# A parallel transformer layer: layernorm, grouped-query attention, gated feed-forward and residual

A Trainium2 kernel in raw Bass, and a series of changes to it. Each change is traced through the code, then its result is given.

The kernel normalizes the input, projects it with sign weights and scales, runs grouped-query attention with a row-maximum shift, and adds attention, feed-forward and the residual into `ffn[i]`, tile by tile. Each engine has its own program, and PE, DVE and Scalar walk ordered step lists, then 32 attention steps per pair of key-value groups, and a `tail` list shared by PE, DVE and SP closes the kernel. Down projections of tiles 0 to 3 fill PE time during the last 16 attention steps, and the other four run in the tail beside the output projections. Attention numerators and sums go through `o_scratch` and come back in five units listed in `NORM`, normalized in `y` with reciprocals broadcast into `ga`. Counting semaphores such as `down_ready`, `normed`, `o_split`, `att_ready` and `out_ready` order every hand-over of an SBUF buffer or PSUM bank.

## The inputs

The reference program's inputs, by name, type and shape:

~~~text
L0_attn_hidden_states: float32 [1, 1024, 512]
L0_attn_q_weight: float32 [512, 512]
L0_attn_q_scale: float32 [512]
L0_attn_k_weight: float32 [128, 512]
L0_attn_k_scale: float32 [128]
L0_attn_v_weight: float32 [128, 512]
L0_attn_v_scale: float32 [128]
L0_attn_o_weight: float32 [512, 512]
L0_attn_o_scale: float32 [512]
L0_ffn_gate_t: int32 [1792, 512]
L0_ffn_up_t: int32 [1792, 512]
L0_ffn_down_t: int32 [512, 1792]
L0_ffn_gate_s: float32 [1792]
L0_ffn_up_s: float32 [1792]
L0_ffn_down_s: float32 [512]
~~~

## The kernel

This version passes the check below. Parts that the changes do not touch are left out, as marked.

~~~python
from contextlib import ExitStack
import concourse.bass as bass
from concourse import mybir
F32 = mybir.dt.float32
F16 = mybir.dt.float16
I32 = mybir.dt.int32
U8 = mybir.dt.uint8
ALU = mybir.AluOpType
ACT = mybir.ActivationFunctionType
AX = mybir.AxisListType
RMAX = bass.bass_isa.ReduceOp.max
P = 128
D = 16
EPS = 1e-5
SMALL = 1e-8
HUGE = 1e6
VTOP = 16384.0
TINY = 1e-30
EXPONENT = 0x7F800000
POW_MIN, POW_MAX = 2.0 ** -126, 2.0 ** 126
Q_GAIN = 16.0
LIFT = 16384.0
def layer_kernel(nc, x, wq, wk, wv, wo, sq, sk, sv, so, gate, up, down, sg, su, sd, out,
                 q_scratch, k_scratch, o_scratch, r_scratch):
    T, H = x.shape
    HC = H // P
    TT = T // P
    HALF = T // 2
    NH, NKV = wq.shape[1] // D, wk.shape[1] // D
    KV = NKV * D
    REP = NH // NKV
    FT = gate.shape[0]
    QT = NH * D // P
    HPT = P // D
    TERMS = 3
    KROWS = TERMS * D
    SROWS = KROWS + 2
    HI = P // 2
    LN = TT // 2
    UNITS = REP * HALF // P
    NQKV = (NH + 2 * NKV) * D
    SCALE = float(D) ** -0.5
    NG = NKV
    NP = NG // 2
    STEPS = 2 * TT
    FU = 2 * FT
    assert KV == P and HC * P == H and QT * P == NH * D and TT % 4 == 0
    K_, V_ = "k", "v"
    PROJ = [K_, 0, V_] + list(range(1, QT))
# ... lines 50 to 52 left out
    dve_order = ("S0 Z0 F0 g0 Z1 G0 Z2 X0 Z3 g1 G1 F1 E2 X1 F2 S1 g2 F3 G2 F4 V2 g3 F5 G3 F6 X3 g4 F7 G4 "
                 "F8 X4 g5 F9 G5 F10 A0 X5 A1 F11 A2 A3 F12 A4 A5 F13 A6 A7 F14 A8 A9 F15 A10 A11 F16 A12 "
                 "A13 F17 A14 A15 F18 A16 F19 A17 A18 F20 A19 A20 F21 A21 A22 F22 A23 A24 F23 A25 A26 "
                 "F24 A27 A28 F25 A29 A30 F26 A31 F27 ")
    act_order = ("F0 E0 W0 E1 X0 F1 X1 F2 E3 F3 F4 V2 E4 F5 F6 X3 E5 F7 F8 X4 F9 F10 X5 F11 F12 F13 F14 "
                 "F15 F16 F17 F18 T0 F19 F20 F21 F22 F23 F24 F25 F26 F27 ")
    def steps_of(order):
        return [(step[0], int(step[1:])) for step in order.split()]
    pe_order, dve_order, act_order = steps_of(pe_order), steps_of(dve_order), steps_of(act_order)
    T_AT = [n for kind, n in pe_order[:pe_order.index(("T", 0))] if kind == "F"][-1]
    assert T_AT % 2 == 0 and len(PROJ) == 6
    assert pe_order.index(("T", 0)) > pe_order.index(("A", UNITS - 1))
    for order in (pe_order, dve_order):
        assert [n for kind, n in order if kind == "F"] == list(range(FU))
        assert [n for kind, n in order if kind == "A"] == list(range(2 * UNITS))
    assert [n for kind, n in act_order if kind == "F"] == list(range(FU))
    VY = PROJ.index(V_) % 2
    V_AT = [n for kind, n in dve_order[:dve_order.index(("V", PROJ.index(V_)))] if kind == "F"][-2]
    WF_BUFS = 4
    NORM = [(t, 0, T) for t in range(QT - 1)] + [(QT - 1, 0, HALF), (QT - 1, HALF, HALF)]
    NU = len(NORM)
    O_INVERT, O_NORM, O_SPLIT = [15, 19, 23, 27], [17, 21, 25, 29], [18, 22, 26, 30]
    FILL = 4
    FILLS = [(i, f, part) for i in range(FILL) for f in range(FT) for part in range(2)]
    D_OUT = [20, 24, 28]
    tail = "O0 C0 O1 C1 O2 C2 O3 D4 D5 O4 O5 D6 O6 D7 O7"
    tail = [(step[0], int(step[1:])) for step in tail.split()]
    T_STEP = 1
    BLOCK = TT * REP
    ROUND = [0, 2, 1, 3]
    def key_tile(r, j):
        return (j + (TT // 2) * (r >= REP // 2)) % TT
    def entry(j, i):
        e = j * REP + i
        e += j > T_STEP
        return e
    def score_bank(e):
        return 4 + e % 3
    T_ENTRY = (T_STEP + 1) * REP
    assert (BLOCK + 1) % 3 == 0
    def exps_before(e):
        return e - 2 if e - 3 < T_ENTRY else max(e - 3, T_ENTRY)
    def at(gp, s):
        gp = gp + s // (2 * STEPS)
        s = s % (2 * STEPS)
        return gp, s // STEPS, s % STEPS // TT, s % TT
    with ExitStack() as ctx:
        def sb(name, shape, dt):
            return ctx.enter_context(nc.sbuf_tensor(name, shape, dt))
        def sem(name):
            return ctx.enter_context(nc.semaphore(name))
        ps = ctx.enter_context(nc.psum_tensor("ps", [P, 8, 512], F32))
        def bank_pair(r):
            return ps[:, 2 * r:2 * r + 2, :].rearrange("p b n -> p (b n)")
        ident = sb("ident", [P, P], F32)
        ones = sb("ones", [P, P], F32)
# ... lines 109 to 268 left out
        def normalize_io(eng, u):
            t, c0, n = NORM[u]
            for hf in range((c0 + n) // HALF):
                eng.wait_ge(osb_free[hf], 16 * (2 * t + 3))
            heads = o_scratch.rearrange("(h z d) n -> h z d n", z=2, d=D)[t * HPT:(t + 1) * HPT]
            eng.dma_start(rsum[:, u, 0:n // D],
                          heads[:, 1, 0, c0:c0 + n].rearrange("h (b n) -> h b n", b=D)).then_inc(sums_loaded[u], 16)
            if t >= 2:
                eng.wait_ge(o_split, t - 1)
            eng.dma_start(y[:, t % 2, c0:c0 + n], heads[:, 0, :, c0:c0 + n]).then_inc(num_loaded[u], 16)
            eng.wait_ge(rsum_ready, u + 1)
            rec = r_scratch[t * HPT:(t + 1) * HPT, c0:c0 + n]
            eng.dma_start(rec.rearrange("h (b n) -> h b n", b=D), rsum[:, u, 0:n // D]).then_inc(rsum_stored[u], 16)
            eng.wait_ge(rsum_stored[u], 16)
            if t >= 1:
                eng.wait_ge(normed, t)
            eng.dma_start(ga[:, c0:c0 + n], rec.unsqueeze(1).to_broadcast([HPT, D, n])).then_inc(rec_loaded[u], 16)
        def rescale(n):
            return k_down[:, 0:1] if PROJ[n] == K_ else q_up[:, PROJ[n]:PROJ[n] + 1]
# ... lines 288 to 290 left out
        def _(sp):
            def load_queries(g, par, hf):
                src = q_scratch[bass.ds(g * REP, REP), :, :, hf * HALF:(hf + 1) * HALF]
                for low in (0, HI):
                    sp.dma_start(qst[low:low + KROWS, par, hf],
                                 src.rearrange("h t d n -> (t d) h n")).then_inc(q_loaded[par][hf], 16)
            def load_keys(buf, loaded, g, par):
                src = k_scratch[bass.ds(g, 1)].rearrange("g t d n -> (g t d) n")
                for b in range(2):
                    sp.dma_start(buf[b * HI:b * HI + KROWS, par, :],
                                 src[:, b * HALF:(b + 1) * HALF]).then_inc(loaded[par], 16)
            def load_shift(v, par, hf):
                sp.wait_ge(shift_ready, v + 1)
                for low in (0, HI):
                    for part in range(2):
                        row = low + KROWS + part
                        dst = qst[row:row + 1, par, hf].rearrange("p h n -> p (h n)")
                        sp.dma_start(dst, shp[:, hf, part, :]).then_inc(shift_loaded[par][hf], 16)
            def load_weights(w_, c0, loaded):
                sp.dma_start(wt[:, :, c0:c0 + w_.shape[1]], w_.rearrange("(c p) o -> p c o", p=P)).then_inc(loaded, 16)
            sp.sem_inc(rows_free, 2)
            sp.sem_inc(scores_free, 3)
# ... lines 313 to 316 left out
            for i in range(TT):
                sp.dma_start(xin[:, i, :], x_v[i]).then_inc(x_loaded[i], 16)
            load_weights(wk, NH * D, wk_loaded)
            load_weights(wq, 0, wq_loaded)
            load_weights(wv, NH * D + KV, wv_loaded)
            sp.dma_start(wot[:, :, :], wo.rearrange("(c p) o -> p c o", p=P)).then_inc(wo_loaded, 16)
            splits = 0
            for what in PROJ:
                if what == V_:
                    continue
                splits += 1
                sp.wait_ge(split_done, splits)
                if what == K_:
                    for term, part in enumerate([0, 0, 1]):
                        sp.dma_start(k_scratch[:, term], parts[:, 0, part, :]).then_inc(parts_stored[0], 16)
                    sp.wait_ge(parts_stored[0], 16 * TERMS)
                    sp.wait_ge(kones_ready, 2)
                    for par in range(2):
                        load_keys(kA, kA_loaded, par, par)
                        load_keys(kB, kB_loaded, par, par)
                else:
                    for term, part in enumerate([0, 1, 0]):
                        sp.dma_start(q_scratch[what * HPT:(what + 1) * HPT, term],
                                     parts[:, (splits - 1) % 2, part, :]).then_inc(parts_stored[(splits - 1) % 2], 16)
                    if what == 0:
                        sp.wait_ge(mag_ready, 2)
                        sp.wait_ge(parts_stored[1], 16 * TERMS)
                        for g in range(2):
                            for hf in range(2):
                                load_queries(g, g, hf)
            sp.wait_ge(parts_stored[0], 16 * TERMS * ((QT + 2) // 2))
            sp.wait_ge(parts_stored[1], 16 * TERMS * ((QT + 1) // 2))
            load_shift(0, 0, 0)
            def half_ended(gp, s, last):
# ... lines 351 to 353 left out
                if not last:
                    sp.wait_ge(scores_ready, (v + 1) * REP * TT)
                    load_queries(g + 2, par, hf)
                    if hf == 0:
                        sp.wait_ge(rows_ready, (g + 1) * 2 * UNITS)
                        load_keys(kA, kA_loaded, g + 2, par)
                    else:
                        load_keys(kB, kB_loaded, g + 2, par)
                if not last or par == 0:
                    load_shift(v + 2, 1 - par, hf)
                sp.wait_ge(pv_free, v + 3)
                sp.dma_start(o_scratch[bass.ds(g * (REP * 2 * D), REP * 2 * D), hf * HALF:(hf + 1) * HALF],
                             osb[:, hf, :]).then_inc(osb_free[hf], 16)
            load_shift(1, 0, 1)
            for gp in range(NP - 1):
                for s in range(TT, 2 * STEPS + 1, TT):
                    half_ended(gp, s, False)
            for s in range(TT, 2 * STEPS + 1, TT):
                half_ended(NP - 1, s, True)
                if s >= STEPS + TT:
                    normalize_io(sp, QT - 1 + (s - STEPS - TT) // TT)
            for kind, i in tail:
                if kind == "O":
                    sp.wait_ge(out_ready, i + 1)
                    sp.dma_start(out.rearrange("(i p) h -> i p h", p=P)[i], ffn[i]).then_inc(out_stored, 16)
            sp.wait_ge(out_stored, 16 * TT)
        @block.gpsimd
        def _(pool):
            def add_residual(i):
                pool.wait_ge(ff_ready, i + 1)
                pool.wait_ge(res_loaded[i % 3], 16 * (i // 3 + 1))
                nc.gpsimd.tensor_tensor(ffn[i], ffn[i], res[:, i % 3, :], ALU.add).then_inc(res_added, 1)
            def load_ffn(f):
                pool.dma_start(wf[:, f % WF_BUFS, 0, :], gate[f]).then_inc(wf_loaded[f % WF_BUFS], 16)
                pool.dma_start(wf[:, f % WF_BUFS, 1, :], up[f]).then_inc(wf_loaded[f % WF_BUFS], 16)
            nc.gpsimd.memset(ident[:, :], 0.0).then_inc(pool_step, 1)
            pool.wait_ge(pool_step, 1)
            nc.gpsimd.affine_select(out=ident[:, :], in_=ident[:, :], compare_op=ALU.not_equal, fill=1.0, base=0,
                                    pattern=[[-1, P]], channel_multiplier=1).then_inc(consts_ready, 1)
            nc.gpsimd.memset(ones[:, :], 1.0).then_inc(consts_ready, 1)
            load_ffn(0)
            nc.gpsimd.memset(pick[:, :, :], 0.0).then_inc(pool_step, 1)
            nc.gpsimd.memset(own[:, :], 1.0).then_inc(pool_step, 1)
            pool.wait_ge(pool_step, 3)
            nc.gpsimd.affine_select(out=pick[:, :, :], in_=pick[:, :, :], compare_op=ALU.not_equal, fill=1.0, base=0,
                                    pattern=[[-D, 2 * QT], [0, REP], [-1, D]],
                                    channel_multiplier=1).then_inc(pick_ready, 1)
            nc.gpsimd.affine_select(out=own[:, :], in_=own[:, :], compare_op=ALU.is_ge, fill=0.0, base=0,
                                    pattern=[[-D, HPT]], channel_multiplier=1).then_inc(pool_step, 1)
            pool.wait_ge(pool_step, 4)
            nc.gpsimd.affine_select(out=own[:, :], in_=own[:, :], compare_op=ALU.is_ge, fill=0.0, base=D - 1,
                                    pattern=[[D, HPT]], channel_multiplier=-1).then_inc(pick_ready, 1)
            nc.gpsimd.memset(vext[:, :, :, :], 1.0).then_inc(consts_ready, 1)
            def magnitudes(sums, part):
                pool.wait_ge(abs_ready, part + 1)
                n = HC * sums.shape[-1] // 4
                of = absolute[:, 0:HC * n].rearrange("p (c n) -> p c n", c=HC)
                nc.gpsimd.tensor_tensor(of[:, 0:2, :], of[:, 0:2, :], of[:, 2:4, :], ALU.add).then_inc(mag_step, 1)
                pool.wait_ge(mag_step, part + 1)
                nc.gpsimd.tensor_tensor(sums, of[:, 0, :], of[:, 1, :], ALU.add).then_inc(mag_ready, 1)
            pool.wait_ge(x_loaded[TT - 1], 16)
            for f in range(1, WF_BUFS):
                load_ffn(f)
            magnitudes(mags, 0)
            pool.wait_ge(gain_ready, 1)
            nc.gpsimd.partition_all_reduce(gain[:, 1:2], gain[:, 0:1], P, RMAX).then_inc(gmax_ready, 1)
            def hidden_low(w):
                f, hf = w // 2, w % 2
                pool.wait_ge(hhi_ready, w + 1)
                nc.gpsimd.tensor_tensor(hlo[:, f, hf * HALF:(hf + 1) * HALF], hb[:, w % 2, :],
                                        hhi[:, f, hf * HALF:(hf + 1) * HALF], ALU.subtract).then_inc(hlo_ready, 1)
            magnitudes(omags, 1)
            def split_max(v, hf):
                pool.wait_ge(max_taken, v + 1)
                nc.gpsimd.tensor_tensor(shp[:, hf, 0, :], mxs[:, :], ones[0:UNITS, :], ALU.mult).then_inc(shift_step, 1)
                pool.wait_ge(shift_step, v + 1)
                nc.gpsimd.tensor_tensor(shp[:, hf, 1, :], mxs[:, :], shp[:, hf, 0, :], ALU.subtract).then_inc(shift_ready, 1)
            for w in range(FU):
                f, hf = w // 2, w % 2
                if w == T_AT + 1:
                    split_max(0, 0)
                if hf == 0 and 1 <= f <= FT - WF_BUFS:
                    pool.wait_ge(up_ready, w)
                    load_ffn(f + WF_BUFS - 1)
                if w == V_AT:
                    pool.wait_ge(vmax_ready, 1)
                    nc.gpsimd.partition_all_reduce(vg[:, 1:2], vg[:, 0:1], P, RMAX).then_inc(vred_ready, 1)
                if w == FU - 1:
                    pool.wait_ge(vext_ready, 1)
                    nc.gpsimd.tensor_copy(vcur[:, 0, :, :], vext[:, :, 0, :]).then_inc(vcur_ready, 1)
                hidden_low(w)
            pool.dma_start(wd[:, :, :], down.rearrange("(f p) h -> p f h", p=P)).then_inc(wd_loaded, 16)
            def next_values(g, par):
                pool.wait_ge(probs_free, 2 + STEPS * g)
                nc.gpsimd.tensor_copy(vcur[:, 1 - par, :, :],
                                      vext[:, :, bass.ds(g + 1, 1), :].rearrange("p k g d -> p k (g d)")).then_inc(vcur_ready, 1)
# ... lines 450 to 461 left out
            for i in range(TT):
                if i >= 3:
                    pool.wait_ge(res_added, i - 2)
                pool.dma_start(res[:, i % 3, :], x_v[i]).then_inc(res_loaded[i % 3], 16)
                if i >= 2:
                    add_residual(i - 2)
# ... lines 468 to 470 left out
        def _(act):
# ... lines 472 to 478 left out
            def xhi_copy(i):
                act.wait_ge(xT_ready, i + 1)
                nc.scalar.copy(xhi[:, :, i * P:(i + 1) * P],
                               ps[:, i % 4, :].rearrange("p (c n) -> p c n", c=HC)).then_inc(xhi_ready, 1)
            def absolute_weights():
                of = absolute.rearrange("p (c n) -> p c n", c=HC)
                act.wait_ge(wk_loaded, 16)
                act.wait_ge(wq_loaded, 16)
                act.wait_ge(wv_loaded, 16)
                nc.scalar.activation(of, wt, ACT.Abs).then_inc(abs_ready, 1)
            for b in range(TT // LN):
                act.wait_ge(stats_ready, LN * (b + 1))
# ... lines 491 to 498 left out
            act.dma_start(sob[:, :], so.to_broadcast([P, H])).then_inc(sob_loaded, 16)
            act.dma_start(dsb[:, :], sd.to_broadcast([P, H])).then_inc(dsb_loaded, 16)
            def hidden_high(n):
                f, hf = n // 2, n % 2
                act.wait_ge(h_ready, n + 1)
                nc.scalar.copy(hhi[:, f, hf * HALF:(hf + 1) * HALF], hb[:, n % 2, :]).then_inc(hhi_ready, 1)
            def take_max(v, bank):
                act.wait_ge(maxT_ready, v + 1)
                act.wait_ge(shift_ready, v)
                nc.scalar.activation(mxs[:, :], ps[0:UNITS, bank, 0:P], ACT.Copy, scale=1.0 / LIFT).then_inc(max_taken, 1)
            splits = 0
            for kind, n in act_order:
# ... lines 511 to 533 left out
                elif kind == "X":
                    splits += 1
                    act.wait_ge(guarded, 2 * n + 2)
                    act.wait_ge(out_factors_ready, 1 if PROJ[n] == K_ else 2)
                    if splits > 2:
                        act.wait_ge(parts_stored[(splits - 1) % 2], 16 * TERMS * ((splits - 1) // 2))
# ... lines 540 to 556 left out
            def load_scale(g, par, r):
                act.reg_load(gam_reg[par][r], gam_words[0:1, bass.ds(g * REP + r, 1)])
            def exps(gp, s, last):
                gp_, par, hf, j = at(gp, s)
                step = gp * (2 * STEPS) + s
                if j == T_STEP + 1 and not (last and s >= STEPS + TT):
                    take_max(gp * 4 + s // TT + 1, score_bank(T_ENTRY))
                act.wait_ge(probs_free, step + 1)
                for i, r in enumerate(ROUND):
                    act.wait_ge(scores_ready, step * REP + i + 1)
                    nc.scalar.activation(probs[:, s % 2, r, :], ps[:, score_bank(entry(j, i)), :], ACT.Exp,
                                         scale=gam_reg[par][r]).then_inc(scores_free, 1)
                if hf == 1 and j >= TT - REP and not (last and par == 1):
                    load_scale(gp_ * 2 + par + 1, 1 - par, j - (TT - REP))
            def take_output(gp, s):
                _, par, hf, _ = at(gp, s - 1)
                v = gp * 4 + s // TT - 1
                act.wait_ge(probs_free, (v + 1) * TT + 2)
                act.wait_ge(osb_free[hf], 16 * (gp * 2 + par + 1))
                nc.scalar.copy(osb[:, hf, :], ps[:, 7, :]).then_inc(pv_free, 1)
            def o_high(u):
                t, c0, n = NORM[u]
                act.wait_ge(normed, u + 1)
                nc.scalar.copy(oparts[:, t, 0, c0:c0 + n], y[:, t % 2, c0:c0 + n]).then_inc(o_hi, 1)
# ... lines 581 to 602 left out
        def _(dve):
# ... lines 604 to 607 left out
            def ln_result(ins):
                nonlocal ln
                ln += 1
                ins.then_inc(ln_step, 1)
                dve.wait_ge(ln_step, ln)
            def x_stats(i):
                dve.wait_ge(x_loaded[i], 16)
                ln_result(nc.vector.bn_stats(stats[:, i % 2, :], xin[:, i, :]))
                nc.vector.bn_aggr(mv[:, i, :], stats[:, i % 2, :]).then_inc(stats_ready, 1)
            def inverse_std(b):
                of = slice(LN * b, LN * (b + 1))
                ln_result(nc.vector.tensor_scalar(half_var[:, of], mv[:, of, 1], EPS, -0.5, ALU.add, ALU.mult))
                dve.wait_ge(std_ready, b + 1)
                ln_result(nc.vector.reciprocal(rstd[:, of], std[:, of]))
                ln_result(nc.vector.tensor_tensor(newton[:, of], rstd[:, of], rstd[:, of], ALU.mult))
                ln_result(nc.vector.tensor_tensor(newton[:, of], newton[:, of], half_var[:, of], ALU.mult))
                ln_result(nc.vector.scalar_tensor_tensor(out=rstd[:, of], in0=newton[:, of], scalar=1.5, in1=rstd[:, of],
                                                         op0=ALU.add, op1=ALU.mult))
            def normalize(i):
                if i >= 4:
                    dve.wait_ge(xT_ready, i - 3)
                nc.vector.tensor_scalar(xn[:, i % 4, :], xin[:, i, :], mv[:, i, 0:1], rstd[:, i:i + 1],
                                        ALU.subtract, ALU.mult).then_inc(xn_ready, 1)
            def x_low(i):
                dve.wait_ge(xhi_ready, i + 1)
                nc.vector.tensor_tensor(xlo[:, :, i * P:(i + 1) * P],
                                        ps[:, i % 4, :].rearrange("p (c n) -> p c n", c=HC),
                                        xhi[:, :, i * P:(i + 1) * P], ALU.subtract).then_inc(xlo_ready, 1)
# ... lines 636 to 652 left out
            def step(ins):
                nonlocal steps
                steps += 1
                ins.then_inc(factor_step, 1)
                dve.wait_ge(factor_step, steps)
# ... lines 658 to 660 left out
            def hidden_factors():
                dve.wait_ge(gmax_ready, 1)
                step(nc.vector.tensor_scalar(gain[:, 2:3], gain[:, 1:2], 8.0, 1e-30, ALU.mult, ALU.max))
                step(nc.vector.reciprocal(gain[:, 3:4], gain[:, 2:3]))
                step(nc.vector.tensor_scalar(usc[:, :], usc[:, :], gain[:, 3:4], None, ALU.mult))
            guards = 0
            def guard(v_, n_):
                nonlocal guards
                mask, repl, less = gb[:, 0:n_], ga[:, 0:n_], gr[:, 0:n_]
                nc.vector.tensor_scalar(repl, v_, 0.0, HUGE, ALU.is_gt, ALU.mult).then_inc(guard_step, 1)
                nc.vector.tensor_scalar(less, v_, 0.0, HUGE, ALU.is_lt, ALU.mult).then_inc(guard_step, 1)
                nc.vector.tensor_scalar(mask, v_, 0.0, 0.0, ALU.mult, ALU.not_equal).then_inc(guard_step, 1)
                dve.wait_ge(guard_step, guards + 2)
                nc.vector.tensor_tensor(repl, repl, less, ALU.subtract).then_inc(guard_step, 1)
                guards += 4
                dve.wait_ge(guard_step, guards)
                return nc.vector.copy_predicated(v_, mask, repl)
            def row_max(n, hf, idx):
                dve.wait_ge(rows_ready, n + 1)
                nc.vector.tensor_reduce(nmx[:, hf, idx:idx + 1], bank_pair(idx % 2), AX.X, ALU.max,
                                        negate=True).then_inc(rows_free, 1)
            splits = 0
            for kind, n in dve_order:
# ... lines 684 to 728 left out
                elif kind == "S":
# ... lines 730 to 733 left out
                    dve.wait_ge(dsb_loaded, 16)
                    nc.vector.tensor_scalar(dsb[:, :], dsb[:, :], gain[:, 2:3], None, ALU.mult).then_inc(dsb_ready, 1)
                elif kind == "g":
                    dve.wait_ge(y_ready, n + 1)
# ... lines 738 to 772 left out
            def step_rows(gp, s, last):
                gp_, par, hf, j = at(gp, s)
                with_rows = not (last and (par == 1 or s == 2 * STEPS))
                ga_ = gp_ * 2 + par + 1
                if with_rows:
                    row_max(ga_ * (2 * UNITS) + hf * UNITS + 2 * j, hf, 2 * j)
                    row_max(ga_ * (2 * UNITS) + hf * UNITS + 2 * j + 1, hf, 2 * j + 1)
            def invert(u):
                dve.wait_ge(sums_loaded[u], 16)
                n = NORM[u][2] // D
                nc.vector.reciprocal(rsum[:, u, 0:n], rsum[:, u, 0:n]).then_inc(rsum_ready, 1)
            def normalize_output(u):
                t, c0, n = NORM[u]
                dve.wait_ge(num_loaded[u], 16)
                dve.wait_ge(rec_loaded[u], 16)
                nc.vector.tensor_tensor(y[:, t % 2, c0:c0 + n], y[:, t % 2, c0:c0 + n], ga[:, c0:c0 + n],
                                        ALU.mult).then_inc(normed, 1)
            def o_low(u):
                t, c0, n = NORM[u]
                dve.wait_ge(o_hi, u + 1)
                nc.vector.tensor_tensor(oparts[:, t, 1, c0:c0 + n], y[:, t % 2, c0:c0 + n], oparts[:, t, 0, c0:c0 + n],
                                        ALU.subtract).then_inc(o_split, 1)
            def down_out(i):
                dve.wait_ge(down_ready, i + 1)
                nc.vector.tensor_tensor(ffn[i], ps[:, i, :], dsb[:, :], ALU.mult).then_inc(ff_ready, 1)
            def rows_out(i):
                dve.wait_ge(oproj_ready, i + 1)
                if i >= 2:
                    dve.wait_ge(out_ready, i - 1)
                nc.vector.tensor_tensor(att[:, i % 2, :], ps[:, i % FILL, :], sob[:, :], ALU.mult).then_inc(att_ready, 1)
                dve.wait_ge(att_ready, 2 * i + 1)
                guard(att[:, i % 2, :], H).then_inc(att_ready, 1)
                dve.wait_ge(att_ready, 2 * i + 2)
                dve.wait_ge(res_added, i + 1)
                nc.vector.tensor_tensor(ffn[i], ffn[i], att[:, i % 2, :], ALU.add).then_inc(out_ready, 1)
            step_rows(0, 0, False)
            for gp in range(NP - 1):
                for s in range(1, 2 * STEPS + 1):
                    step_rows(gp, s, False)
            for s in range(1, 2 * STEPS):
                step_rows(NP - 1, s, True)
                if s in O_INVERT:
                    invert(O_INVERT.index(s))
                if s in O_NORM:
                    normalize_output(O_NORM.index(s))
                if s in O_SPLIT:
                    o_low(O_SPLIT.index(s))
                if s in D_OUT:
                    down_out(D_OUT.index(s))
            down_out(FILL - 1)
            for kind, i in tail:
                if kind == "C":
                    (invert, normalize_output, o_low)[i](NU - 1)
                elif kind == "D":
                    down_out(i)
                else:
                    rows_out(i)
        @block.tensor
        def _(pe):
            pe.wait_ge(consts_ready, 1)
            for i in range(TT):
                pe.wait_ge(xn_ready, i + 1)
                if i >= 4:
                    pe.wait_ge(xlo_ready, i - 3)
                for c in range(HC):
                    mm = nc.tensor.transpose(ps[:, i % 4, c * P:(c + 1) * P], xn[:, i % 4, c * P:(c + 1) * P], ident[:, :])
                mm.then_inc(xT_ready, 1)
            def sum_magnitudes(part):
                pe.wait_ge(mag_ready, part + 1)
                if part == 0:
                    pe.wait_ge(consts_ready, 2)
                    for col in range(QT + 1):
                        nc.tensor.matmul(ps[:, 7, col:col + 1], mags[:, col * P:(col + 1) * P], ones[:, 0:1],
                                         start=True, stop=True)
                    mm = nc.tensor.matmul(ps[:, 7, KV:2 * KV], ones[:, :], mags[:, NH * D + KV:NQKV], start=True, stop=True)
                else:
                    pe.wait_ge(y_ready, 3)
                    mm = nc.tensor.matmul(ps[:, 0, :], ones[:, :], omags, start=True, stop=True)
                mm.then_inc(sums_ready, 1)
            def head_factors(stage):
                if stage == 0:
                    pe.wait_ge(pick_ready, 1)
                    pe.wait_ge(power_ready, 1)
                    for t in range(QT):
                        mm = nc.tensor.matmul(ps[:, 7, 2 * KV + t:2 * KV + t + 1], pick[:, t, :], power[:, QT:QT + 1],
                                              start=True, stop=True)
                    mm.then_inc(both_ready, 1)
                elif stage == 1:
                    pe.wait_ge(product_ready, 1)
                    nc.tensor.transpose(ps[0:QT, 7, 3 * KV:4 * KV], both[:, :], ident[:, :]).then_inc(productT_ready, 1)
                elif stage == 2:
                    pe.wait_ge(diag_ready, 1)
# ... lines 865 to 867 left out
            def project(n):
                what = PROJ[n]
                pe.wait_ge(sign_ready, 1 if n == 0 else 2)
                pe.wait_ge(xlo_ready, TT)
                if n >= 2:
# ... lines 873 to 882 left out
                else:
                    c0 = NH * D if what == K_ else what * P
                    for hf in range(2):
                        for c in range(HC):
                            for xs in (xhi, xlo):
                                mm = nc.tensor.matmul(ps[:, 2 * (n % 2) + hf, :], sgn[:, c, c0:c0 + P],
                                                      xs[:, c, hf * HALF:(hf + 1) * HALF],
                                                      start=(c == 0 and xs is xhi), stop=(c == HC - 1 and xs is xlo))
                mm.then_inc(proj_ready, 1)
            def feed_forward(w):
                f, hf = w // 2, w % 2
                pe.wait_ge(wf_loaded[f % WF_BUFS], 32 * (f // WF_BUFS + 1))
                pe.wait_ge(xlo_ready, LN if w == 0 else TT)
                if w == 1:
                    pe.wait_ge(factors_ready, 2)
# ... lines 898 to 902 left out
                for z, ready in ((0, gate_ready), (1, up_ready)):
                    for c in range(HC):
                        for xs in (xhi, xlo):
                            mm = nc.tensor.matmul(ps[:, 4 + 2 * (w % 2) + z, :], wf[:, f % WF_BUFS, z, c * P:(c + 1) * P],
                                                  xs[:, c, hf * HALF:(hf + 1) * HALF],
                                                  start=(c == 0 and xs is xhi), stop=(c == HC - 1 and xs is xlo))
                    mm.then_inc(ready, 1)
            def half_rows(par, hf, idx, b):
                head, qt = idx // (HALF // P), idx % (HALF // P)
                low = b * HI
                return nc.tensor.matmul(ps[:, 2 * (idx % 2) + b, :],
                                        qst[low:low + KROWS, par, hf, head, qt * P:(qt + 1) * P],
                                        kA[low:low + KROWS, par, :], start=True, stop=True)
            def rows(n, par, hf, idx):
                pe.wait_ge(rows_free, n + 1)
                half_rows(par, hf, idx, 0)
                half_rows(par, hf, idx, 1).then_inc(rows_ready, 1)
            def transpose_max(v, hf, bank):
                pe.wait_ge(rows_free, 2 + (v + 1) * UNITS)
                nc.tensor.transpose(ps[0:UNITS, bank, 0:P], nmx[:, hf, :], ident[:, :]).then_inc(maxT_ready, 1)
            for kind, n in pe_order:
                if kind == "P":
                    project(n)
                elif kind == "S":
                    sum_magnitudes(n)
                elif kind == "Z":
                    head_factors(n)
                elif kind == "F":
                    feed_forward(n)
                elif kind == "A":
                    if n == 0:
                        pe.wait_ge(y_ready, len(PROJ))
                        pe.wait_ge(kA_loaded[0], 32)
                    if n % UNITS == 0:
                        pe.wait_ge(q_loaded[0][n // UNITS], 32)
                    rows(n, 0, n // UNITS, n % UNITS)
                elif kind == "T":
                    pe.wait_ge(h_ready, T_AT)
                    transpose_max(0, 0, 6)
            def down_proj(i, f, part):
                if f == 0 and part == 0:
                    if i < 4:
                        pe.wait_ge(wd_loaded, 16)
                        pe.wait_ge(rows_free, 2 + NG * 2 * UNITS)
                    elif i < 7:
                        pe.wait_ge(scores_free, 3 + NG * STEPS * REP)
                    else:
                        pe.wait_ge(pv_free, 2 + 2 * NG)
                mm = nc.tensor.matmul(ps[:, i, :], (hhi, hlo)[part][:, f, i * P:(i + 1) * P], wd[:, f, :],
                                      start=(f == 0 and part == 0), stop=(f == FT - 1 and part == 1))
                if f == FT - 1 and part == 1:
                    mm.then_inc(down_ready, 1)
            def scores(gp, s, last, opening=False):
                gp_, par, hf, j = at(gp, s)
                block_ = gp * 4 + s // TT
                if j == 0:
                    pe.wait_ge(q_loaded[par][hf], 32 * (gp_ + 1))
                    pe.wait_ge(shift_loaded[par][hf], 64 * (gp_ + 1))
                    if hf == 0:
                        pe.wait_ge(kB_loaded[par], 32 * (gp_ + 1))
                with_rows = not (last and par == 1)
                if with_rows and j == 0:
                    pe.wait_ge(q_loaded[1 - par][hf], 32 * (gp_ + par + 1))
                    if hf == 0:
                        pe.wait_ge(kA_loaded[1 - par], 32 * (gp_ + par + 1))
                if not with_rows:
                    fill = list(range(len(FILLS) * (s - STEPS) // STEPS, len(FILLS) * (s - STEPS + 1) // STEPS))
                transposes = not (last and s >= STEPS + TT)
                for i, r in enumerate(ROUND):
                    kt = key_tile(r, j)
                    half = kt // (TT // 2)
# ... lines 974 to 978 left out
                    if opening and i == 2:
                        pe.wait_ge(h_ready, FU)
                    nc.tensor.matmul(ps[:, score_bank(e), :],
                                     kB[low:low + SROWS, par, kt % (TT // 2) * P:(kt % (TT // 2) + 1) * P],
                                     qst[low:low + SROWS, par, hf, r, :], start=True, stop=True).then_inc(scores_ready, 1)
                    idx = 2 * j + i // 2
                    if with_rows and i < REP - 1:
# ... lines 986 to 988 left out
                        if i % 2 == 1:
                            mm.then_inc(rows_ready, 1)
                        if i == REP - 2:
                            half_rows(1 - par, hf, idx, half).then_inc(rows_ready, 1)
# ... lines 993 to 999 left out
                if j == T_STEP and transposes:
                    pe.wait_ge(scores_free, block_ * BLOCK + exps_before(T_ENTRY) + 3)
                    transpose_max(block_ + 1, 1 - hf, score_bank(T_ENTRY))
            def times_values(gp, s, part, cut):
                gp_, par, hf, j = at(gp, s)
                step_ = gp * (2 * STEPS) + s
# ... lines 1006 to 1012 left out
                for r in range(REP):
                    mm = nc.tensor.matmul(ps[32 * r:32 * r + 32, 7, of], vcur[:, par, key_tile(r, j), :],
                                          probs[:, s % 2, r, of], start=(j == 0 and part == 0),
                                          stop=(j == TT - 1 and part == cut - 1))
                if part == cut - 1:
                    mm.then_inc(probs_free, 1)
            pe.wait_ge(h_ready, FU - 1)
            pe.wait_ge(kones_ready, 2)
            scores(0, 0, False, opening=True)
            for gp in range(NP - 1):
                for s in range(2 * STEPS):
                    scores(gp, s + 1, False)
            for s in range(2 * STEPS - 1):
                scores(NP - 1, s + 1, True)
            times_values(NP - 1, 2 * STEPS - 1, 0, 1)
            def out_proj(i):
                pe.wait_ge(sign_ready, 3)
                pe.wait_ge(o_split, NU if i >= TT // 2 else NU - 1)
                if i < FILL:
                    pe.wait_ge(ff_ready, i + 1)
                else:
                    pe.wait_ge(att_ready, 2 * (i - FILL) + 1)
                for t in range(QT):
                    for part in range(2):
                        mm = nc.tensor.matmul(ps[:, i % FILL, :], oparts[:, t, part, i * P:(i + 1) * P], sgno[:, t, :],
                                              start=(t == 0 and part == 0), stop=(t == QT - 1 and part == 1))
                mm.then_inc(oproj_ready, 1)
            for kind, i in tail:
                if kind == "O":
                    out_proj(i)
                elif kind == "D":
                    for f in range(FT):
                        for part in range(2):
                            down_proj(i, f, part)
_INS = ["x", "wq", "wk", "wv", "wo", "sq", "sk", "sv", "so", "gate", "up", "down", "sg", "su", "sd"]
def kernel(L0_attn_hidden_states, L0_attn_q_weight, L0_attn_q_scale, L0_attn_k_weight, L0_attn_k_scale,
           L0_attn_v_weight, L0_attn_v_scale, L0_attn_o_weight, L0_attn_o_scale, L0_ffn_gate_t, L0_ffn_up_t,
           L0_ffn_down_t, L0_ffn_gate_s, L0_ffn_up_s, L0_ffn_down_s):
    import numpy as np
    import concourse.bacc as bacc
    from concourse.bass_utils import run_bass_kernel_spmd
    _, T, H = L0_attn_hidden_states.shape
    FT = L0_ffn_gate_t.shape[0] // P
    def columns(v):
        return np.ascontiguousarray(np.asarray(v).reshape(-1, P).T)
    def tiles(w):
        w = np.asarray(w).reshape(FT, P, H // P, P)
        return np.ascontiguousarray(w.transpose(0, 3, 2, 1)).reshape(FT, P, H)
    def turned(w):
        return np.ascontiguousarray(np.asarray(w).T)
    def row(v):
        return np.ascontiguousarray(np.asarray(v).reshape(1, -1))
    arrays = {
        "x": np.ascontiguousarray(np.asarray(L0_attn_hidden_states).reshape(T, H)),
        "wq": turned(L0_attn_q_weight), "wk": turned(L0_attn_k_weight),
        "wv": turned(L0_attn_v_weight), "wo": turned(L0_attn_o_weight),
        "sq": columns(L0_attn_q_scale), "sk": columns(L0_attn_k_scale),
        "sv": row(L0_attn_v_scale), "so": row(L0_attn_o_scale),
        "gate": tiles(L0_ffn_gate_t), "up": tiles(L0_ffn_up_t), "down": turned(L0_ffn_down_t),
        "sg": columns(L0_ffn_gate_s), "su": columns(L0_ffn_up_s), "sd": row(L0_ffn_down_s),
    }
    NH = arrays["wq"].shape[1] // D
    NKV = arrays["wk"].shape[1] // D
    nc = bacc.Bacc("TRN2", target_bir_lowering=False, num_devices=1)
    args = [nc.dram_tensor(n, arrays[n].shape, mybir.dt.from_np(arrays[n].dtype), kind="ExternalInput").ap() for n in _INS]
    args.append(nc.dram_tensor("out", (T, H), F32, kind="ExternalOutput").ap())
    args.append(nc.dram_tensor("q_scratch", (NH, 3, D, T), F16, kind="Internal").ap())
    args.append(nc.dram_tensor("k_scratch", (NKV, 3, D, T), F16, kind="Internal").ap())
    args.append(nc.dram_tensor("o_scratch", (NH * 2 * D, T), F32, kind="Internal").ap())
    args.append(nc.dram_tensor("r_scratch", (NH, T), F32, kind="Internal").ap())
    layer_kernel(nc, *args)
    r = run_bass_kernel_spmd(nc, [arrays], core_ids=[0])
    return r.results[0]["out"].reshape(1, T, H)
~~~

## The check

Each version is built for the chip and then run in the instruction-level simulator with its race detector on. The run must end, and the outputs must be finite and agree with the reference within bounds. A version can fail by a data race (a PSUM bank conflict among them), a semaphore race, a deadlock, NaN or inf, wrong values, a read of memory that it has not written, or a refusal by the build. The simulator fills memory that was never written with NaN and refuses most reads of bytes that still belong to an earlier tile.

## Change 1, to the kernel above

~~~diff
--- before.py
+++ after.py
@@ -71,11 +71,13 @@
     WF_BUFS = 4
     NORM = [(t, 0, T) for t in range(QT - 1)] + [(QT - 1, 0, HALF), (QT - 1, HALF, HALF)]
     NU = len(NORM)
-    O_INVERT, O_NORM, O_SPLIT = [15, 19, 23, 27], [17, 21, 25, 29], [18, 22, 26, 30]
+    O_INVERT, O_NORM, O_SPLIT = [15, 19, 23, 27], [18, 22, 26, 30], [19, 23, 27, 31]
     FILL = 4
     FILLS = [(i, f, part) for i in range(FILL) for f in range(FT) for part in range(2)]
     D_OUT = [20, 24, 28]
-    tail = "O0 C0 O1 C1 O2 C2 O3 D4 D5 O4 O5 D6 O6 D7 O7"
+    tail = "O0 C0 O1 C1 O2 C2 O3 D4 D5 O4 O5 D6 O6 O7 D7"
+    assert tail.split()[-2:] == [f"O{TT - 1}", f"D{TT - 1}"]
+    LAST_PARTS = [slice(z * H // 2, (z + 1) * H // 2) for z in range(2)]
     tail = [(step[0], int(step[1:])) for step in tail.split()]
     T_STEP = 1
     BLOCK = TT * REP
@@ -373,16 +375,24 @@
                 if s >= STEPS + TT:
                     normalize_io(sp, QT - 1 + (s - STEPS - TT) // TT)
             for kind, i in tail:
-                if kind == "O":
+                if kind == "O" and i < TT - 1:
                     sp.wait_ge(out_ready, i + 1)
                     sp.dma_start(out.rearrange("(i p) h -> i p h", p=P)[i], ffn[i]).then_inc(out_stored, 16)
-            sp.wait_ge(out_stored, 16 * TT)
+            for z, of in enumerate(LAST_PARTS):
+                sp.wait_ge(out_ready, TT + z)
+                sp.dma_start(out.rearrange("(i p) h -> i p h", p=P)[TT - 1][:, of], ffn[TT - 1][:, of]).then_inc(out_stored, 16)
+            sp.wait_ge(out_stored, 16 * (TT - 1 + len(LAST_PARTS)))
         @block.gpsimd
         def _(pool):
             def add_residual(i):
-                pool.wait_ge(ff_ready, i + 1)
+                to = ffn[i]
+                if i == TT - 1:
+                    to = att[:, i % 2, :]
+                    pool.wait_ge(att_ready, 2 * i + 2)
+                else:
+                    pool.wait_ge(ff_ready, i + 1)
                 pool.wait_ge(res_loaded[i % 3], 16 * (i // 3 + 1))
-                nc.gpsimd.tensor_tensor(ffn[i], ffn[i], res[:, i % 3, :], ALU.add).then_inc(res_added, 1)
+                nc.gpsimd.tensor_tensor(to, to, res[:, i % 3, :], ALU.add).then_inc(res_added, 1)
             def load_ffn(f):
                 pool.dma_start(wf[:, f % WF_BUFS, 0, :], gate[f]).then_inc(wf_loaded[f % WF_BUFS], 16)
                 pool.dma_start(wf[:, f % WF_BUFS, 1, :], up[f]).then_inc(wf_loaded[f % WF_BUFS], 16)
@@ -802,9 +812,18 @@
                 nc.vector.tensor_tensor(att[:, i % 2, :], ps[:, i % FILL, :], sob[:, :], ALU.mult).then_inc(att_ready, 1)
                 dve.wait_ge(att_ready, 2 * i + 1)
                 guard(att[:, i % 2, :], H).then_inc(att_ready, 1)
+                if i == TT - 1:
+                    return
                 dve.wait_ge(att_ready, 2 * i + 2)
                 dve.wait_ge(res_added, i + 1)
                 nc.vector.tensor_tensor(ffn[i], ffn[i], att[:, i % 2, :], ALU.add).then_inc(out_ready, 1)
+            def last_out(z):
+                i, of = TT - 1, LAST_PARTS[z]
+                dve.wait_ge(down_ready, TT + z)
+                nc.vector.tensor_tensor(ffn[i][:, of], ps[:, i, of], dsb[:, of], ALU.mult).then_inc(ff_ready, 1)
+                dve.wait_ge(res_added, TT)
+                dve.wait_ge(ff_ready, TT + z)
+                nc.vector.tensor_tensor(ffn[i][:, of], ffn[i][:, of], att[:, i % 2, of], ALU.add).then_inc(out_ready, 1)
             step_rows(0, 0, False)
             for gp in range(NP - 1):
                 for s in range(1, 2 * STEPS + 1):
@@ -823,6 +842,9 @@
             for kind, i in tail:
                 if kind == "C":
                     (invert, normalize_output, o_low)[i](NU - 1)
+                elif kind == "D" and i == TT - 1:
+                    for z in range(len(LAST_PARTS)):
+                        last_out(z)
                 elif kind == "D":
                     down_out(i)
                 else:
@@ -939,8 +961,8 @@
                 elif kind == "T":
                     pe.wait_ge(h_ready, T_AT)
                     transpose_max(0, 0, 6)
-            def down_proj(i, f, part):
-                if f == 0 and part == 0:
+            def down_proj(i, f, part, of=slice(0, H)):
+                if f == 0 and part == 0 and of.start == 0:
                     if i < 4:
                         pe.wait_ge(wd_loaded, 16)
                         pe.wait_ge(rows_free, 2 + NG * 2 * UNITS)
@@ -948,7 +970,7 @@
                         pe.wait_ge(scores_free, 3 + NG * STEPS * REP)
                     else:
                         pe.wait_ge(pv_free, 2 + 2 * NG)
-                mm = nc.tensor.matmul(ps[:, i, :], (hhi, hlo)[part][:, f, i * P:(i + 1) * P], wd[:, f, :],
+                mm = nc.tensor.matmul(ps[:, i, of], (hhi, hlo)[part][:, f, i * P:(i + 1) * P], wd[:, f, of],
                                       start=(f == 0 and part == 0), stop=(f == FT - 1 and part == 1))
                 if f == FT - 1 and part == 1:
                     mm.then_inc(down_ready, 1)
@@ -1041,9 +1063,10 @@
                 if kind == "O":
                     out_proj(i)
                 elif kind == "D":
-                    for f in range(FT):
-                        for part in range(2):
-                            down_proj(i, f, part)
+                    for of in (LAST_PARTS if i == TT - 1 else [slice(0, H)]):
+                        for f in range(FT):
+                            for part in range(2):
+                                down_proj(i, f, part, of)
 _INS = ["x", "wq", "wk", "wv", "wo", "sq", "sk", "sv", "so", "gate", "up", "down", "sg", "su", "sd"]
 def kernel(L0_attn_hidden_states, L0_attn_q_weight, L0_attn_q_scale, L0_attn_k_weight, L0_attn_k_scale,
            L0_attn_v_weight, L0_attn_v_scale, L0_attn_o_weight, L0_attn_o_scale, L0_ffn_gate_t, L0_ffn_up_t,
~~~

The change runs all four O_NORM and O_SPLIT entries a step later, swaps the last two tail steps, adds the last residual into att, and projects, combines and stores the last tile in two column halves. Two things are to be checked: whether PE's second-half matmuls and last_out(0)'s read of ps bank 7 are kept apart in time, and whether each half's store waits for its own out_ready count.

On PE the `D7` step runs `for of in (LAST_PARTS if i == TT - 1 else [slice(0, H)])`. Its first 28 matmuls fill columns 0-255 of bank 7, and the last of them raises `down_ready` to 8. The next 28 write columns 256-511 of the same bank. Their `of.start` is 256, so `if f == 0 and part == 0 and of.start == 0` skips every wait. DVE's `last_out(0)` waits `down_ready, TT + z`, which is 8, and then reads columns 0-255 of bank 7. No line holds PE back until that read ends. The Trainium skill's page "PSUM — Partial Sum Buffer" says that two engines on one bank and quadrant collide even at disjoint columns, so the halves do not separate them.

`out_ready` is 7 after `rows_out(6)`, and the two `last_out` calls raise it to 8 and 9. SP waits for 8 and 9, and nine stores match `16 * (TT - 1 + len(LAST_PARTS))`. The stores hold, but PE writes bank 7 while DVE reads it, which is a data race.

Verdict: it fails with a data race.

Result: the version failed with a data race.

~~~text
PsumBankConflict: PSUM bank conflict (core 0): DVE READ(ps) and the earlier PE WRITE(ps) both use PSUM bank 7, partitions 0-31, and nothing orders them: the earlier instruction is PE instruction #2949 and engine DVE is only synchronized with PE instructions through #2921. Two engines may not access one 2048-byte PSUM bank within the same 32-partition quadrant at the same time, reads included and whether or not their bytes overlap (here partitions 0-127 on PE and 0-127 on DVE): the bank is one single-ported RAM per partition and the hardware does not arbitrate. On trn2 the NEFF runs to completion and NRT reports TRAINIUM_NC_ERROR_TYPE_PSUM_COLLISION (NRT_EXEC_COMPLETED_WITH_ERR, code 1004), a colliding read can return corrupted data and a colliding Activation or DVE write is mostly dropped; measured for every pairing of a PE write, an Activation read or write and a DVE read or write in one block, clean across quadrants and across banks. Order the two with a semaphore wait, or put them on different banks. (neuron-cc's scheduler fences such pairs, in a pass concourse does not run; Tile serializes the accesses to each PSUM bank.)
[cut]
~~~

## Change 2, to the kernel above

~~~diff
--- before.py
+++ after.py
@@ -75,7 +75,9 @@
     FILL = 4
     FILLS = [(i, f, part) for i in range(FILL) for f in range(FT) for part in range(2)]
     D_OUT = [20, 24, 28]
-    tail = "O0 C0 O1 C1 O2 C2 O3 D4 D5 O4 O5 D6 O6 D7 O7"
+    tail = "O0 C0 O1 C1 O2 C2 O3 D4 D5 O4 O5 D6 O6 O7 D7"
+    assert tail.split()[-2:] == [f"O{TT - 1}", f"D{TT - 1}"]
+    LAST_PARTS = [slice(z * H // 2, (z + 1) * H // 2) for z in range(2)]
     tail = [(step[0], int(step[1:])) for step in tail.split()]
     T_STEP = 1
     BLOCK = TT * REP
@@ -380,9 +382,14 @@
         @block.gpsimd
         def _(pool):
             def add_residual(i):
-                pool.wait_ge(ff_ready, i + 1)
+                to = ffn[i]
+                if i == TT - 1:
+                    to = att[:, i % 2, :]
+                    pool.wait_ge(att_ready, 2 * i + 2)
+                else:
+                    pool.wait_ge(ff_ready, i + 1)
                 pool.wait_ge(res_loaded[i % 3], 16 * (i // 3 + 1))
-                nc.gpsimd.tensor_tensor(ffn[i], ffn[i], res[:, i % 3, :], ALU.add).then_inc(res_added, 1)
+                nc.gpsimd.tensor_tensor(to, to, res[:, i % 3, :], ALU.add).then_inc(res_added, 1)
             def load_ffn(f):
                 pool.dma_start(wf[:, f % WF_BUFS, 0, :], gate[f]).then_inc(wf_loaded[f % WF_BUFS], 16)
                 pool.dma_start(wf[:, f % WF_BUFS, 1, :], up[f]).then_inc(wf_loaded[f % WF_BUFS], 16)
~~~

The change swaps O7 and D7 in the shared tail order and has GpSimd add the last tile's residual into att instead of ffn. Two things are to be checked: whether rows_out(7) reads ffn[7] only after down_out(7) has written it, and whether the residual add into att[:, 1, :] is ordered by att_ready and res_added between the guard and the final add.

The DVE tail now calls `rows_out(7)` before `down_out(7)`, and both bodies are unchanged. `rows_out(7)` ends with `nc.vector.tensor_tensor(ffn[i], ffn[i], att[:, i % 2, :], ALU.add)`, which reads and writes `ffn[7]`. Then `down_out(7)` waits for `down_ready` 8 and writes `ffn[7]`. That wait counts PE work only, and DVE never waits for `out_ready` 8. The add therefore uses an `ffn[7]` without the down projection, and no semaphore stands between the two DVE writes. The Trainium skill's page "VectorE: DVE Perf Modes" says that the pipeline drain between two operations is not a data-visibility fence.

`att_ready` is 15 after the product and 16 after the guard. GpSimd waits for 16, adds into `att[:, 1, :]` and raises `res_added` to 8, for which DVE waits. That place holds.

The write of `down_out(7)` races with the add, and with SP's store, which `out_ready` 8 releases. The wrong sum would show only in the comparison after the run, so the race is met first.

Verdict: it fails with a data race.

Result: the version failed with a data race.

~~~text
RaceCondition: Single-core race (core 0)
WRITE(wf) without proper synchronization with prior op WRITE(wf) which is DVE instruction #501, but this WRITE is only synchronized with DVE instructions through #500.
Prior Instruction I-3157 : DVE TensorTensor wait:S[res_added]>=8 out=[dt.float32@wf_set+512:[[2048, 128], [1, 512]]] in=[dt.float32@wf_set+512:[[2048, 128], [1, 512]], dt.float32@room2_set+512:[[4096, 128], [1, 512]]] op=AluOpType.add  update:S[out_ready]++1
Current Instruction I-3159 : DVE TensorTensor wait:S[down_ready]>=8 out=[dt.float32@wf_set+512:[[2048, 128], [1, 512]]] in=[dt.float32@ps_set+3584:[[4096, 128], [1, 512]], dt.float32@dsb_set:[[512, 128], [1, 512]]] op=AluOpType.mult  update:S[ff_ready]++1
~~~

## Change 3, to the kernel above

~~~diff
--- before.py
+++ after.py
@@ -71,7 +71,7 @@
     WF_BUFS = 4
     NORM = [(t, 0, T) for t in range(QT - 1)] + [(QT - 1, 0, HALF), (QT - 1, HALF, HALF)]
     NU = len(NORM)
-    O_INVERT, O_NORM, O_SPLIT = [15, 19, 23, 27], [17, 21, 25, 29], [18, 22, 26, 30]
+    O_INVERT, O_NORM, O_SPLIT = [15, 19, 23, 27], [18, 22, 26, 29], [19, 23, 27, 30]
     FILL = 4
     FILLS = [(i, f, part) for i in range(FILL) for f in range(FT) for part in range(2)]
     D_OUT = [20, 24, 28]
~~~

The change moves the first three O_NORM steps and the first three O_SPLIT steps one step later, leaving the fourth of each in place. Two things are to be checked: whether the waits on normed, o_hi and o_split still form no cycle with the D_OUT waits on down_ready, and whether normalize_io reloads y and ga only after their earlier readers have finished.

From step 16 of the last pair `par == 1` makes `with_rows` False, so `step_rows` issues nothing and the lists only order calls. Step 19 tests `O_INVERT` before `O_SPLIT`, so `invert(1)` now precedes `o_low(0)`; units 1 and 2 swap alike, and all else on DVE keeps its order. `invert(u + 1)` waits for `sums_loaded[u + 1]`, whose DMA stands in `normalize_io` before that call's `o_split` and `normed` waits. The call for unit u asks at most for `normed` u and `o_split` u - 1, both raised earlier on DVE. `o_high(u)` needs `normed` u + 1, also raised already. The fills behind `down_ready` wait on `wd_loaded`, `rows_free` and, through PE's program order, Scalar's exponentials, and each `down_out` keeps its place among the `normalize_output` calls that Scalar waits for. No circle closes.

A reload of `y[:, t % 2, c0:c0 + n]` waits for `o_split` t - 1, raised by `o_low(t - 2)`, itself behind `o_hi` t - 1. A reload of `ga` waits for `normed` t, raised by `normalize_output(t - 1)`. Unit 4 also has t = 3, and unit 2 last read its columns. Each count comes from the reader itself, so later calls only delay the reload.

Verdict: it passes the check.

Result: the version passed the check.

## Change 4, on top of change 3

~~~diff
--- before.py
+++ after.py
@@ -71,7 +71,7 @@
     WF_BUFS = 4
     NORM = [(t, 0, T) for t in range(QT - 1)] + [(QT - 1, 0, HALF), (QT - 1, HALF, HALF)]
     NU = len(NORM)
-    O_INVERT, O_NORM, O_SPLIT = [15, 19, 23, 27], [18, 22, 26, 29], [19, 23, 27, 30]
+    O_INVERT, O_NORM, O_SPLIT = [15, 19, 23, 27], [18, 22, 26, 30], [19, 23, 27, 31]
     FILL = 4
     FILLS = [(i, f, part) for i in range(FILL) for f in range(FT) for part in range(2)]
     D_OUT = [20, 24, 28]
~~~

The change moves the last O_NORM entry from step 29 to 30 and the last O_SPLIT entry from step 30 to 31. Two things are to be checked: whether the Vector and Scalar loops both still reach the code for unit 3 before the tail, and whether normalize_output(3) has finished reading ga before the first guard in rows_out overwrites it.

The DVE loop is `for s in range(1, 2 * STEPS)`, steps 1 to 31, so `normalize_output(3)` at 30 and `o_low(3)` at 31 are inside it. `step_rows` issues nothing from step 16 on, because `with_rows` is False there. The DVE order thus stays `down_out(2)`, `normalize_output(3)`, `o_low(3)`, `down_out(3)`. Scalar's loop is left out, but PE's tail waits for `scores_free` at `3 + NG * STEPS * REP` = 515, three initial counts and one per exponential, so Scalar's steps run through 31, the largest entry of either list. `o_high(3)` waits for `normed` 4, which needs only `down_ready` 3 from the fills, 84 of them at seven per step, complete in step 27. Unit 3 is reached on both sides.

`normalize_output(3)` reads `ga[:, 0:512]`, and the guard of `rows_out(0)` writes `ga[:, 0:n_]` with 512 columns. `rows_out(0)` waits for `oproj_ready` 1, and `out_proj(0)` for `o_split` 4. `o_low(3)` raises that after `o_hi` 4, and `o_high(3)` raises `o_hi` after `normed` 4, which marks the read as finished. Unit 4 uses columns 512-1023, outside the guard.

Verdict: it passes the check.

Result: the version passed the check.

## Change 5, on top of change 4

~~~diff
--- before.py
+++ after.py
@@ -75,7 +75,10 @@
     FILL = 4
     FILLS = [(i, f, part) for i in range(FILL) for f in range(FT) for part in range(2)]
     D_OUT = [20, 24, 28]
-    tail = "O0 C0 O1 C1 O2 C2 O3 D4 D5 O4 O5 D6 O6 D7 O7"
+    tail = "O0 C0 O1 C1 O2 C2 O3 D4 D5 O4 O5 D6 O6 O7 D7"
+    assert tail.split()[-2:] == [f"O{TT - 1}", f"D{TT - 1}"]
+    LAST_PARTS = [slice(z * H // 2, (z + 1) * H // 2) for z in range(2)]
+    LAST_BANK = FILL
     tail = [(step[0], int(step[1:])) for step in tail.split()]
     T_STEP = 1
     BLOCK = TT * REP
@@ -380,9 +383,14 @@
         @block.gpsimd
         def _(pool):
             def add_residual(i):
-                pool.wait_ge(ff_ready, i + 1)
+                to = ffn[i]
+                if i == TT - 1:
+                    to = att[:, i % 2, :]
+                    pool.wait_ge(att_ready, 2 * i + 2)
+                else:
+                    pool.wait_ge(ff_ready, i + 1)
                 pool.wait_ge(res_loaded[i % 3], 16 * (i // 3 + 1))
-                nc.gpsimd.tensor_tensor(ffn[i], ffn[i], res[:, i % 3, :], ALU.add).then_inc(res_added, 1)
+                nc.gpsimd.tensor_tensor(to, to, res[:, i % 3, :], ALU.add).then_inc(res_added, 1)
             def load_ffn(f):
                 pool.dma_start(wf[:, f % WF_BUFS, 0, :], gate[f]).then_inc(wf_loaded[f % WF_BUFS], 16)
                 pool.dma_start(wf[:, f % WF_BUFS, 1, :], up[f]).then_inc(wf_loaded[f % WF_BUFS], 16)
@@ -802,9 +810,18 @@
                 nc.vector.tensor_tensor(att[:, i % 2, :], ps[:, i % FILL, :], sob[:, :], ALU.mult).then_inc(att_ready, 1)
                 dve.wait_ge(att_ready, 2 * i + 1)
                 guard(att[:, i % 2, :], H).then_inc(att_ready, 1)
+                if i == TT - 1:
+                    return
                 dve.wait_ge(att_ready, 2 * i + 2)
                 dve.wait_ge(res_added, i + 1)
                 nc.vector.tensor_tensor(ffn[i], ffn[i], att[:, i % 2, :], ALU.add).then_inc(out_ready, 1)
+            def last_out(z):
+                i, of = TT - 1, LAST_PARTS[z]
+                dve.wait_ge(down_ready, TT + z)
+                nc.vector.tensor_tensor(ffn[i][:, of], ps[:, i if z == 0 else LAST_BANK, of], dsb[:, of], ALU.mult).then_inc(ff_ready, 1)
+                dve.wait_ge(res_added, TT)
+                dve.wait_ge(ff_ready, TT + z)
+                nc.vector.tensor_tensor(ffn[i][:, of], ffn[i][:, of], att[:, i % 2, of], ALU.add).then_inc(out_ready, 1)
             step_rows(0, 0, False)
             for gp in range(NP - 1):
                 for s in range(1, 2 * STEPS + 1):
@@ -823,6 +840,9 @@
             for kind, i in tail:
                 if kind == "C":
                     (invert, normalize_output, o_low)[i](NU - 1)
+                elif kind == "D" and i == TT - 1:
+                    for z in range(len(LAST_PARTS)):
+                        last_out(z)
                 elif kind == "D":
                     down_out(i)
                 else:
@@ -939,16 +959,19 @@
                 elif kind == "T":
                     pe.wait_ge(h_ready, T_AT)
                     transpose_max(0, 0, 6)
-            def down_proj(i, f, part):
+            def down_proj(i, f, part, of=slice(0, H)):
+                bank = i if of.start == 0 else LAST_BANK
                 if f == 0 and part == 0:
-                    if i < 4:
+                    if bank != i:
+                        pe.wait_ge(ff_ready, LAST_BANK + 1)
+                    elif i < 4:
                         pe.wait_ge(wd_loaded, 16)
                         pe.wait_ge(rows_free, 2 + NG * 2 * UNITS)
                     elif i < 7:
                         pe.wait_ge(scores_free, 3 + NG * STEPS * REP)
                     else:
                         pe.wait_ge(pv_free, 2 + 2 * NG)
-                mm = nc.tensor.matmul(ps[:, i, :], (hhi, hlo)[part][:, f, i * P:(i + 1) * P], wd[:, f, :],
+                mm = nc.tensor.matmul(ps[:, bank, of], (hhi, hlo)[part][:, f, i * P:(i + 1) * P], wd[:, f, of],
                                       start=(f == 0 and part == 0), stop=(f == FT - 1 and part == 1))
                 if f == FT - 1 and part == 1:
                     mm.then_inc(down_ready, 1)
@@ -1041,9 +1064,10 @@
                 if kind == "O":
                     out_proj(i)
                 elif kind == "D":
-                    for f in range(FT):
-                        for part in range(2):
-                            down_proj(i, f, part)
+                    for of in (LAST_PARTS if i == TT - 1 else [slice(0, H)]):
+                        for f in range(FT):
+                            for part in range(2):
+                                down_proj(i, f, part, of)
 _INS = ["x", "wq", "wk", "wv", "wo", "sq", "sk", "sv", "so", "gate", "up", "down", "sg", "su", "sd"]
 def kernel(L0_attn_hidden_states, L0_attn_q_weight, L0_attn_q_scale, L0_attn_k_weight, L0_attn_k_scale,
            L0_attn_v_weight, L0_attn_v_scale, L0_attn_o_weight, L0_attn_o_scale, L0_ffn_gate_t, L0_ffn_up_t,
~~~

The change swaps O7 and D7, adds the last residual into att, and computes the last down projection in two column halves, the second in bank LAST_BANK. Two things are to be checked: whether the ff_ready wait frees bank 4 before the second half's matmuls write it, and whether SP's store of ffn[7] on out_ready starts only after both last_out calls have finished.

PE's second run of matmuls uses `LAST_BANK`, which is `FILL` = 4, and first waits `ff_ready, LAST_BANK + 1`, which is 5. The calls `down_out(0)` to `down_out(4)` raise `ff_ready` one by one, so 5 means that the read of bank 4 has finished. `out_proj` stays in banks 0-3, `last_out(0)` reads bank 7, and `last_out(1)` reads bank 4 only at `down_ready` 9. The bank is free.

`rows_out(7)` now returns before its final add, so `out_ready` stands at 7 after `rows_out(6)`. `last_out(0)` raises it to 8 and `last_out(1)` to 9. SP's loop is unchanged: its last `O` step waits `out_ready, i + 1`, which is 8, and copies all 512 columns of `ffn[7]`.

At 8 only columns 0-255 are complete. `last_out(1)` still writes columns 256-511 twice, with the product and then with the sum, and SP waits for neither. The store's read and those DVE writes are unordered, so a chip could store old bytes too. This is a data race.

Verdict: it fails with a data race.

Result: the version failed with a data race.

~~~text
RaceCondition: Single-core race (core 0)
READ(wf) without proper synchronization with prior op WRITE(wf) which is DVE instruction #503, but this READ is only synchronized with DVE instructions through #502. The current op is SDMA packets on HWDGE queue of SP (qSPDynamicHW) engines 0,1,2,3,4,5,6,7,8,9,10,11,12,13,14,15 (#186 on engine 0).
Prior Instruction I-3161 : DVE TensorTensor wait:S[down_ready]>=9 out=[dt.float32@wf_set+768:[[2048, 128], [1, 256]]] in=[dt.float32@ps_set+2304:[[4096, 128], [1, 256]], dt.float32@dsb_set+256:[[512, 128], [1, 256]]] op=AluOpType.mult  update:S[ff_ready]++1
[cut]
~~~

## Change 6, on top of change 4

~~~diff
--- before.py
+++ after.py
@@ -75,7 +75,10 @@
     FILL = 4
     FILLS = [(i, f, part) for i in range(FILL) for f in range(FT) for part in range(2)]
     D_OUT = [20, 24, 28]
-    tail = "O0 C0 O1 C1 O2 C2 O3 D4 D5 O4 O5 D6 O6 D7 O7"
+    tail = "O0 C0 O1 C1 O2 C2 O3 D4 D5 O4 O5 D6 O6 O7 D7"
+    assert tail.split()[-2:] == [f"O{TT - 1}", f"D{TT - 1}"]
+    LAST_PARTS = [slice(z * H // 2, (z + 1) * H // 2) for z in range(2)]
+    LAST_BANK = FILL
     tail = [(step[0], int(step[1:])) for step in tail.split()]
     T_STEP = 1
     BLOCK = TT * REP
@@ -373,16 +376,24 @@
                 if s >= STEPS + TT:
                     normalize_io(sp, QT - 1 + (s - STEPS - TT) // TT)
             for kind, i in tail:
-                if kind == "O":
+                if kind == "O" and i < TT - 1:
                     sp.wait_ge(out_ready, i + 1)
                     sp.dma_start(out.rearrange("(i p) h -> i p h", p=P)[i], ffn[i]).then_inc(out_stored, 16)
-            sp.wait_ge(out_stored, 16 * TT)
+            for z, of in enumerate(LAST_PARTS):
+                sp.wait_ge(out_ready, TT + z)
+                sp.dma_start(out.rearrange("(i p) h -> i p h", p=P)[TT - 1][:, of], ffn[TT - 1][:, of]).then_inc(out_stored, 16)
+            sp.wait_ge(out_stored, 16 * (TT - 1 + len(LAST_PARTS)))
         @block.gpsimd
         def _(pool):
             def add_residual(i):
-                pool.wait_ge(ff_ready, i + 1)
+                to = ffn[i]
+                if i == TT - 1:
+                    to = att[:, i % 2, :]
+                    pool.wait_ge(att_ready, 2 * i + 2)
+                else:
+                    pool.wait_ge(ff_ready, i + 1)
                 pool.wait_ge(res_loaded[i % 3], 16 * (i // 3 + 1))
-                nc.gpsimd.tensor_tensor(ffn[i], ffn[i], res[:, i % 3, :], ALU.add).then_inc(res_added, 1)
+                nc.gpsimd.tensor_tensor(to, to, res[:, i % 3, :], ALU.add).then_inc(res_added, 1)
             def load_ffn(f):
                 pool.dma_start(wf[:, f % WF_BUFS, 0, :], gate[f]).then_inc(wf_loaded[f % WF_BUFS], 16)
                 pool.dma_start(wf[:, f % WF_BUFS, 1, :], up[f]).then_inc(wf_loaded[f % WF_BUFS], 16)
@@ -802,9 +813,18 @@
                 nc.vector.tensor_tensor(att[:, i % 2, :], ps[:, i % FILL, :], sob[:, :], ALU.mult).then_inc(att_ready, 1)
                 dve.wait_ge(att_ready, 2 * i + 1)
                 guard(att[:, i % 2, :], H).then_inc(att_ready, 1)
+                if i == TT - 1:
+                    return
                 dve.wait_ge(att_ready, 2 * i + 2)
                 dve.wait_ge(res_added, i + 1)
                 nc.vector.tensor_tensor(ffn[i], ffn[i], att[:, i % 2, :], ALU.add).then_inc(out_ready, 1)
+            def last_out(z):
+                i, of = TT - 1, LAST_PARTS[z]
+                dve.wait_ge(down_ready, TT + z)
+                nc.vector.tensor_tensor(ffn[i][:, of], ps[:, i, of], dsb[:, of], ALU.mult).then_inc(ff_ready, 1)
+                dve.wait_ge(res_added, TT)
+                dve.wait_ge(ff_ready, TT + z)
+                nc.vector.tensor_tensor(ffn[i][:, of], ffn[i][:, of], att[:, i % 2, of], ALU.add).then_inc(out_ready, 1)
             step_rows(0, 0, False)
             for gp in range(NP - 1):
                 for s in range(1, 2 * STEPS + 1):
@@ -823,6 +843,9 @@
             for kind, i in tail:
                 if kind == "C":
                     (invert, normalize_output, o_low)[i](NU - 1)
+                elif kind == "D" and i == TT - 1:
+                    for z in range(len(LAST_PARTS)):
+                        last_out(z)
                 elif kind == "D":
                     down_out(i)
                 else:
@@ -939,16 +962,19 @@
                 elif kind == "T":
                     pe.wait_ge(h_ready, T_AT)
                     transpose_max(0, 0, 6)
-            def down_proj(i, f, part):
+            def down_proj(i, f, part, of=slice(0, H)):
+                bank = i if of.start == 0 else LAST_BANK
                 if f == 0 and part == 0:
-                    if i < 4:
+                    if bank != i:
+                        pe.wait_ge(ff_ready, LAST_BANK + 1)
+                    elif i < 4:
                         pe.wait_ge(wd_loaded, 16)
                         pe.wait_ge(rows_free, 2 + NG * 2 * UNITS)
                     elif i < 7:
                         pe.wait_ge(scores_free, 3 + NG * STEPS * REP)
                     else:
                         pe.wait_ge(pv_free, 2 + 2 * NG)
-                mm = nc.tensor.matmul(ps[:, i, :], (hhi, hlo)[part][:, f, i * P:(i + 1) * P], wd[:, f, :],
+                mm = nc.tensor.matmul(ps[:, bank, of], (hhi, hlo)[part][:, f, i * P:(i + 1) * P], wd[:, f, of],
                                       start=(f == 0 and part == 0), stop=(f == FT - 1 and part == 1))
                 if f == FT - 1 and part == 1:
                     mm.then_inc(down_ready, 1)
@@ -1041,9 +1067,10 @@
                 if kind == "O":
                     out_proj(i)
                 elif kind == "D":
-                    for f in range(FT):
-                        for part in range(2):
-                            down_proj(i, f, part)
+                    for of in (LAST_PARTS if i == TT - 1 else [slice(0, H)]):
+                        for f in range(FT):
+                            for part in range(2):
+                                down_proj(i, f, part, of)
 _INS = ["x", "wq", "wk", "wv", "wo", "sq", "sk", "sv", "so", "gate", "up", "down", "sg", "su", "sd"]
 def kernel(L0_attn_hidden_states, L0_attn_q_weight, L0_attn_q_scale, L0_attn_k_weight, L0_attn_k_scale,
            L0_attn_v_weight, L0_attn_v_scale, L0_attn_o_weight, L0_attn_o_scale, L0_ffn_gate_t, L0_ffn_up_t,
~~~

The change swaps O7 and D7, adds the last residual into att, and computes and stores the last tile in two column halves, the second accumulated in bank LAST_BANK. Two things are to be checked: whether down_out(4) has finished reading bank 4 before the second half's matmuls write it, and whether the out_ready and out_stored counts match one store per half.

The second half's matmuls go to `LAST_BANK` = 4 after `pe.wait_ge(ff_ready, LAST_BANK + 1)`. A count of 5 is raised by `down_out(4)`, bank 4's reader, so the overwrite is safe. `out_ready` is 7 after `rows_out(6)`, and 8 and 9 after the two `last_out` calls. SP waits for 8 and 9, and seven whole stores plus two halves give `16 * (TT - 1 + len(LAST_PARTS))`. Both places hold.

The read in `last_out` decides. It multiplies `ps[:, i, of]` for both halves, with i = 7. For z = 1 that is bank 7, columns 256-511, while the sums lie in bank 4, which `last_out` never reads.

The `D7` matmuls in bank 7 write columns 0-255 only. The Trainium skill's page "PSUM — Partial Sum Buffer" says that a group's first matmul clears status bits and leaves unwritten bytes with their old data. Columns 256-511 therefore still hold the attention sums that `take_output` copied from `ps[:, 7, :]`. They are written and finite, and every wait is met. The last tile's right half gets attention sums times `dsb` instead of its down projection.

Verdict: it gives wrong values.

Result: the version gave wrong values.

~~~text
output 0 (1, 1024, 512): relative error 5.595e-02 (under 2e-2 is asked for); farthest at (0, 999, 426): -34.408668518066406 for 29.617340087890625
~~~
